# # First version of a fused gated linear-attention layer and five-matrix FFN, written as a hand-synchronised four-stage software pipeline over sixteen 512-token blocks

A Trainium2 kernel in raw Bass, reviewed for correctness before it was run.

## The reference

~~~python
import numpy as np
import jax
import jax.numpy as jnp
def _softmax(x, axis=-1):
    return jax.nn.softmax(x, axis=axis)
def _gelu(x):
    return jax.nn.gelu(x, approximate=True)
def _silu(x):
    return jax.nn.silu(x)
def _sigmoid(x):
    return jax.nn.sigmoid(x)
def _layernorm(x, axis=-1, eps=1e-05):
    m = jnp.mean(x, axis=axis, keepdims=True)
    v = jnp.var(x, axis=axis, keepdims=True)
    return (x - m) / jnp.sqrt(v + eps)
def _scatter_add(tgt, idx, src, axis=0):
    return tgt.at[idx].add(src)
def _segment_sum(src, seg, n):
    return jax.ops.segment_sum(src, seg, n)
kernel_name = 'mk_seq_postln_d1_jaxref_r8_9f75f5'
def setup_inputs(seed: int=0):
    np.random.seed(seed)
    _w = jnp.asarray
    def _L0_attn_setup():
        import jax, jax.numpy as jnp
        import numpy as np
        B, S, D, H = (4, 256, 128, 16)
        HD = D // H
        LB = 0.0
        EPS = 1e-05
        key = jax.random.key(seed)
        ks = jax.random.split(key, 8)
        s = 1.0 / np.sqrt(D)
        W = lambda k: jax.random.normal(k, (D, D), jnp.float32) * s
        return {'x': jax.random.normal(ks[0], (B, S, D), jnp.float32), 'Wq': W(ks[1]), 'Wk': W(ks[2]), 'Wv': W(ks[3]), 'Wf': W(ks[4]), 'bf': jnp.zeros((D,), jnp.float32), 'Wg': W(ks[5]), 'Wout': W(ks[6]), 'gamma': jnp.ones((D,), jnp.float32), 'beta': jnp.zeros((D,), jnp.float32)}
    _L0_attn_in = _L0_attn_setup()
    def _L0_ffn_setup():
        import jax, jax.numpy as jnp
        import numpy as np
        D_IN, D_HID = (128, 512)
        def _ternary(key, shape):
            return jax.random.randint(key, shape, -1, 2).astype(jnp.float32)
        def _tlin(x, w, s):
            return jnp.einsum('bsi,oi->bso', x, w) * s
        key = jax.random.key(seed)
        ks = jax.random.split(key, 12)
        inv = lambda fan: 1.0 / np.sqrt(fan).astype(np.float32)
        return {'x': jax.random.normal(ks[0], (4, 256, D_IN), dtype=jnp.float32), 'w1_w': _ternary(ks[1], (D_HID, D_IN)), 'w1_s': jax.random.uniform(ks[2], (D_HID,), dtype=jnp.float32) * inv(D_IN), 'w2_w': _ternary(ks[3], (D_HID, D_IN)), 'w2_s': jax.random.uniform(ks[4], (D_HID,), dtype=jnp.float32) * inv(D_IN), 'h1_w': _ternary(ks[5], (D_HID, D_HID)), 'h1_s': jax.random.uniform(ks[6], (D_HID,), dtype=jnp.float32) * inv(D_HID), 'h2_w': _ternary(ks[7], (D_HID, D_HID)), 'h2_s': jax.random.uniform(ks[8], (D_HID,), dtype=jnp.float32) * inv(D_HID), 'w3_w': _ternary(ks[9], (D_IN, D_HID)), 'w3_s': jax.random.uniform(ks[10], (D_IN,), dtype=jnp.float32) * inv(D_HID)}
    _L0_ffn_in = _L0_ffn_setup()
    _d = {'L0_attn_x': _L0_attn_in['x'], 'L0_attn_Wq': _L0_attn_in['Wq'], 'L0_attn_Wk': _L0_attn_in['Wk'], 'L0_attn_Wv': _L0_attn_in['Wv'], 'L0_attn_Wf': _L0_attn_in['Wf'], 'L0_attn_bf': _L0_attn_in['bf'], 'L0_attn_Wg': _L0_attn_in['Wg'], 'L0_attn_Wout': _L0_attn_in['Wout'], 'L0_attn_gamma': _L0_attn_in['gamma'], 'L0_attn_beta': _L0_attn_in['beta'], 'L0_ffn_w1_w': _L0_ffn_in['w1_w'], 'L0_ffn_w1_s': _L0_ffn_in['w1_s'], 'L0_ffn_w2_w': _L0_ffn_in['w2_w'], 'L0_ffn_w2_s': _L0_ffn_in['w2_s'], 'L0_ffn_h1_w': _L0_ffn_in['h1_w'], 'L0_ffn_h1_s': _L0_ffn_in['h1_s'], 'L0_ffn_h2_w': _L0_ffn_in['h2_w'], 'L0_ffn_h2_s': _L0_ffn_in['h2_s'], 'L0_ffn_w3_w': _L0_ffn_in['w3_w'], 'L0_ffn_w3_s': _L0_ffn_in['w3_s']}
    _x0 = _d['L0_attn_x']
    _d['L0_attn_x'] = jax.random.normal(jax.random.fold_in(jax.random.key(seed), 1), (8, 1024, 128), dtype=_x0.dtype)
    del _x0
    return _d
def reference(L0_attn_x, L0_attn_Wq, L0_attn_Wk, L0_attn_Wv, L0_attn_Wf, L0_attn_bf, L0_attn_Wg, L0_attn_Wout, L0_attn_gamma, L0_attn_beta, L0_ffn_w1_w, L0_ffn_w1_s, L0_ffn_w2_w, L0_ffn_w2_s, L0_ffn_h1_w, L0_ffn_h1_s, L0_ffn_h2_w, L0_ffn_h2_s, L0_ffn_w3_w, L0_ffn_w3_s):
    def _L0_attn_ref(x, Wq, Wk, Wv, Wf, bf, Wg, Wout, gamma, beta):
        import jax, jax.numpy as jnp
        import numpy as np
        B, S, D, H = (4, 256, 128, 16)
        HD = D // H
        LB = 0.0
        EPS = 1e-05
        b, s, d = x.shape
        q = (x @ Wq).reshape(b, s, H, HD)
        k = (x @ Wk).reshape(b, s, H, HD)
        v = (x @ Wv).reshape(b, s, H, HD)
        fg = jax.nn.sigmoid(x @ Wf + bf).reshape(b, s, H, HD)
        fg = LB + (1.0 - LB) * fg
        qs, ks_, vs, gs = (jnp.moveaxis(t, 1, 0) for t in (q, k, v, fg))
        def step(state, inp):
            qt, kt, vt, gt = inp
            state = state * gt[..., None] + vt[..., None] * kt[..., None, :]
            out_t = jnp.einsum('bhij,bhj->bhi', state, qt)
            return (state, out_t)
        state0 = jnp.zeros((b, H, HD, HD), x.dtype)
        _, outs = jax.lax.scan(step, state0, (qs, ks_, vs, gs))
        out = jnp.moveaxis(outs, 0, 1).reshape(b, s, d)
        mu = out.mean(-1, keepdims=True)
        var = out.var(-1, keepdims=True)
        out = (out - mu) * jax.lax.rsqrt(var + EPS) * gamma + beta
        out = out * jax.nn.silu(x @ Wg)
        return out @ Wout
    def _L0_ffn_ref(x, w1_w, w1_s, w2_w, w2_s, h1_w, h1_s, h2_w, h2_s, w3_w, w3_s):
        import jax, jax.numpy as jnp
        import numpy as np
        D_IN, D_HID = (128, 512)
        def _ternary(key, shape):
            return jax.random.randint(key, shape, -1, 2).astype(jnp.float32)
        def _tlin(x, w, s):
            return jnp.einsum('bsi,oi->bso', x, w) * s
        h = jax.nn.silu(_tlin(x, w1_w, w1_s)) * _tlin(x, w2_w, w2_s)
        h = jax.nn.gelu(_tlin(h, h1_w, h1_s), approximate=False)
        h = jax.nn.gelu(_tlin(h, h2_w, h2_s), approximate=False)
        return _tlin(h, w3_w, w3_s)
    x = L0_attn_x
    x = _layernorm(x + _L0_attn_ref(x, L0_attn_Wq, L0_attn_Wk, L0_attn_Wv, L0_attn_Wf, L0_attn_bf, L0_attn_Wg, L0_attn_Wout, L0_attn_gamma, L0_attn_beta), axis=-1)
    x = _layernorm(x + _L0_ffn_ref(x, L0_ffn_w1_w, L0_ffn_w1_s, L0_ffn_w2_w, L0_ffn_w2_s, L0_ffn_h1_w, L0_ffn_h1_s, L0_ffn_h2_w, L0_ffn_h2_s, L0_ffn_w3_w, L0_ffn_w3_s), axis=-1)
    return x
_drawn_inputs = setup_inputs
def setup_inputs(seed=0):
    import zlib
    import numpy as np
    out = dict(_drawn_inputs(seed))
    spreads = {'L0_attn_bf': (0.0, 0.445), 'L0_attn_gamma': (1.0, 0.2), 'L0_attn_beta': (0.0, 0.1)}
    factors = {'L0_ffn_w1_w': 8.0,
     'L0_ffn_w1_s': 8.0,
     'L0_ffn_w2_w': 8.0,
     'L0_ffn_w2_s': 8.0,
     'L0_ffn_h1_w': 8.0,
     'L0_ffn_h1_s': 8.0,
     'L0_ffn_h2_w': 8.0,
     'L0_ffn_h2_s': 8.0,
     'L0_ffn_w3_w': 8.0,
     'L0_ffn_w3_s': 8.0}
    for name, (base, spread) in spreads.items():
        noise = np.random.default_rng([zlib.crc32(name.encode()), seed]).standard_normal(out[name].shape)
        drawn = base * np.exp(spread * noise) if base else spread * noise
        out[name] = jnp.asarray(drawn.astype(out[name].dtype))
    for name, factor in factors.items():
        out[name] = (out[name] * factor).astype(out[name].dtype)
    return out
~~~

## The kernel

A first version; none has passed the check yet.

The kernel runs both layers in one program, 512 tokens at a time, with four blocks in flight at lags 0 to 3. Four head steps are unrolled, a register loop covers twelve steps in pairs, and three tail steps drain the pipeline. Each compute producer of the pipeline owns a semaphore seeded so that one formula, block number plus 3, serves head, loop and tail alike. The recurrence runs as vector scans over K rows broadcast through DRAM, and the FFN uses float32r high and low parts whose weight-low products are skipped when a run-time flag shows they are zero.

~~~python
def build_program(nc, x_d, wproj_d, wffn_d, w3_d, cols_d, ident_d, out_d):
    from contextlib import ExitStack
    import concourse.mybir as mybir
    from concourse.alu_op_type import AluOpType as ALU
    f32, f32r, i32 = mybir.dt.float32, mybir.dt.float32r, mybir.dt.int32
    ACT = mybir.ActivationFunctionType
    AX = mybir.AxisListType
    B, S, D = x_d.shape
    P = 128
    HD = 8
    T = 512
    NC_ = T // P
    NB = B * S // T
    PER_SEQ = S // T
    HID = w3_d.shape[1] // D * P
    NH = HID // P
    EPS = 1e-5
    assert D == P and PER_SEQ == 2 and NB % 2 == 0
    xb = x_d.rearrange("b (u c p) d -> (b u) p c d", c=NC_, p=P)
    ob = out_d.rearrange("b (u c p) d -> (b u) p c d", c=NC_, p=P)
    bounce = nc.dram_tensor("qk_bounce", (2, 2, P, T), f32, kind="Internal").ap()
    ctx = ExitStack()
    with ctx:
        def sb(name, shape, dt=f32):
            return ctx.enter_context(nc.sbuf_tensor(name, shape, dt))
        NPROJ = wproj_d.shape[1] // D
        wproj = sb("wproj", [P, NPROJ, D])
        WQ, WK, WV, WF, WG, WO = (wproj[:, n, :] for n in range(NPROJ))
        NW = wffn_d.shape[1]
        whi = sb("whi", [P, NW], f32r)
        wlo = sb("wlo", [P, NW], f32r)
        w3 = sb("w3", [P, NH, D])
        ident = sb("ident", [P, P])
        cols = sb("cols", [P, cols_d.shape[1]])
        BF, GAMMA, BETA, S3 = (cols[:, n:n + 1] for n in range(4))
        S1, S2, SH1, SH2 = (lambda t, a=4 + a * NH: cols[:, a + t:a + t + 1] for a in range(4))
        half_bf = sb("half_bf", [P, 1])
        eps4 = sb("eps4", [P, NC_])
        mhalf4 = sb("mhalf4", [P, NC_])
        low_max = sb("low_max", [P, 1])
        low_any = sb("low_any", [P, 1])
        ones_col = sb("ones_col", [P, 1])
        flag = sb("flag", [1, 1], i32)
        x_in = [sb(f"x_in{p}", [P, NC_, D]) for p in range(2)]
        x_res = [sb(f"x_res{p}", [P, NC_, D]) for p in range(2)]
        xT = sb("xT", [P, T])
        qk = sb("qk", [P, 2, T])
        KJ = [sb(f"KJ{p}", [P, HD, T]) for p in range(2)]
        QJ = [sb(f"QJ{p}", [P, HD, T]) for p in range(2)]
        v = [sb(f"v{p}", [P, T]) for p in range(2)]
        g = [sb(f"g{p}", [P, T]) for p in range(2)]
        gate = [sb(f"gate{p}", [P, T]) for p in range(2)]
        carry = sb("carry", [P, HD])
        o = sb("o", [P, T])
        o_norm = sb("o_norm", [P, NC_, D])
        y = sb("y", [P, T])
        x1 = [sb(f"x1_{p}", [P, NC_, D]) for p in range(2)]
        x1hi = sb("x1hi", [P, T], f32r)
        x1lo = sb("x1lo", [P, T], f32r)
        h = sb("h", [P, NH, T])
        h1hi = sb("h1hi", [P, NH, T], f32r)
        h1lo = sb("h1lo", [P, NH, T], f32r)
        h2hi = sb("h2hi", [P, NH, T], f32r)
        h2lo = sb("h2lo", [P, NH, T], f32r)
        h3 = sb("h3", [P, NH, T])
        z = sb("z", [P, T])
        res = [sb(f"res{p}", [P, NC_, D]) for p in range(2)]
        stats = {k: sb(f"stats_{k}", [P, NC_, 6]) for k in "o12"}
        mv = {k: sb(f"mv_{k}", [P, NC_, 2]) for k in "o12"}
        rstd = {k: sb(f"rstd_{k}", [P, NC_]) for k in "o12"}
        F = [ctx.enter_context(nc.psum_tensor(f"F{b}", [P, T], f32)) for b in range(4)]
        G = [ctx.enter_context(nc.psum_tensor(f"G{b}", [P, T], f32)) for b in range(4)]
        (ps_oT, ps_yT, ps_att, ps_w3, ps_xT, ps_x1T, ps_q, ps_k, ps_zT, ps_gate, ps_v, ps_f) = (
            G[n % 4] for n in range(12))
        weights_have_low_parts = True
        regs = {}
        class Block_:
            def __init__(self, off, i=None):
                self.off, self.i = off, i
            def __sub__(self, d):
                return Block_(self.off - d, self.i)
            def __add__(self, d):
                return Block_(self.off + d, self.i)
            @property
            def parity(self):
                return self.off % 2
            def number(self):
                return self.off if self.i is None else self.i * 2 + self.off
            def scaled(self, eng, by_pair, const):
                if self.i is None:
                    return const
                key = (id(eng), by_pair, const)
                if key not in regs:
                    regs[key] = eng.snap(self.i * by_pair + const)
                return regs[key]
        every_event = []
        class Event:
            def __init__(self, name, owner):
                self.sem = ctx.enter_context(nc.semaphore(name))
                self.owner = owner
                every_event.append(self)
            def seed(self, eng):
                eng.sem_inc(self.sem, 2)
            def on(self, instruction, block=None):
                instruction.then_inc(self.sem, 1)
            def wait(self, eng, block):
                eng.wait_ge(self.sem, block.scaled(eng, 2, block.off + 3))
        class DmaEvent:
            def __init__(self, name, owner):
                self.sems = [ctx.enter_context(nc.semaphore(f"{name}{p}")) for p in range(2)]
                self.owner = owner
                every_event.append(self)
            def seed(self, eng):
                for s in self.sems:
                    eng.sem_inc(s, 16)
            def on(self, instruction, block):
                instruction.then_inc(self.sems[block.parity], 16)
            def wait(self, eng, block):
                eng.wait_ge(self.sems[block.parity], block.scaled(eng, 16, 16 * (block.off // 2 + 2)))
        def events(owner, names):
            return [Event(n, owner) for n in names.split()]
        PE, DV, AC, PO, SP = "tensor", "vector", "scalar", "gpsimd", "sync"
        ld_in, ld_res, st_qk, ld_K, ld_Q, st_out = (
            DmaEvent(n, SP) for n in ("ld_in", "ld_res", "st_qk", "ld_K", "ld_Q", "st_out"))
        pe_xT, pe_q, pe_k, pe_v, pe_f, pe_g, pe_oT, pe_yT, pe_att, pe_x1T, pe_w3, pe_zT = events(
            PE, "pe_xT pe_q pe_k pe_v pe_f pe_g pe_oT pe_yT pe_att pe_x1T pe_w3 pe_zT")
        pe_up = events(PE, " ".join(f"pe_up{t}" for t in range(NH)))
        pe_h1 = events(PE, " ".join(f"pe_h1_{t}" for t in range(NH)))
        pe_h2 = events(PE, " ".join(f"pe_h2_{t}" for t in range(NH)))
        ac_xT, ac_q, ac_k, ac_v, ac_f, ac_gate, ac_y, ac_x1hi, ac_z = events(
            AC, "ac_xT ac_q ac_k ac_v ac_f ac_gate ac_y ac_x1hi ac_z")
        ac_silu = events(AC, " ".join(f"ac_silu{t}" for t in range(NH)))
        ac_h1hi = events(AC, " ".join(f"ac_h1hi{t}" for t in range(NH)))
        ac_h2 = events(AC, " ".join(f"ac_h2_{t}" for t in range(NH)))
        ac_h2hi = events(AC, " ".join(f"ac_h2hi{t}" for t in range(NH)))
        ac_h3 = events(AC, " ".join(f"ac_h3_{t}" for t in range(NH)))
        dv_g, dv_o, dv_y, dv_r1, dv_x1lo, dv_r2, dv_carry = events(DV, "dv_g dv_o dv_y dv_r1 dv_x1lo dv_r2 dv_carry")
        NPAIR = HD // 2
        dv_kv = events(DV, " ".join(f"dv_kv{t}" for t in range(NPAIR)))
        dv_scan = events(DV, " ".join(f"dv_scan{t}" for t in range(NPAIR)))
        dv_qs = events(DV, " ".join(f"dv_qs{t}" for t in range(NPAIR)))
        dv_add = events(DV, " ".join(f"dv_add{t}" for t in range(NPAIR)))
        dv_h = events(DV, " ".join(f"dv_h{t}" for t in range(NH)))
        dv_st = dict(zip("o12", events(DV, "dv_st_o dv_st_1 dv_st_2")))
        dv_mv = dict(zip("o12", events(DV, "dv_mv_o dv_mv_1 dv_mv_2")))
        dv_n = dict(zip("o12", events(DV, "dv_norm_o dv_norm_1 dv_norm_2")))
        po_ve = dict(zip("o12", events(PO, "po_ve_o po_ve_1 po_ve_2")))
        po_rstd = dict(zip("o12", events(PO, "po_rstd_o po_rstd_1 po_rstd_2")))
        po_h1lo = events(PO, " ".join(f"po_h1lo{t}" for t in range(NH)))
        po_h2lo = events(PO, " ".join(f"po_h2lo{t}" for t in range(NH)))
        setup = {k: ctx.enter_context(nc.semaphore(f"setup_{k}")) for k in ("dma", "raw", "hi", "lo", "dve", "pe", "flag", "pool")}
        def queue_step(blk, first=0, last=NB - 1):
            q_ = []
            def at(engine, lag, fn):
                if blk.i is not None or first <= blk.off - lag <= last:
                    q_.append((engine, lag, fn))
            def load_x(e, n):
                pe_xT.wait(e, n - 2)
                ld_in.on(e.dma_start(x_in[n.parity][:], xb[n.number()]), n)
            def load_res(e, n):
                dv_n["1"].wait(e, n - 2)
                ld_res.on(e.dma_start(x_res[n.parity][:], xb[n.number()]), n)
            def transpose4(e, out, src, wait_by=None):
                for c in range(NC_):
                    last = e.transpose(out[:, c * P:(c + 1) * P], src[:, c * P:(c + 1) * P], ident[:])
                return last
            def ln_stats(key, src, ready):
                def fn(e, n):
                    ready(e, n)
                    po_rstd[key].wait(e, n - 1)
                    for c in range(NC_):
                        last = e.bn_stats(stats[key][:, c, :], src(n)[:, c * P:(c + 1) * P])
                    dv_st[key].on(last)
                    dv_st[key].wait(e, n)
                    for c in range(NC_):
                        last = e.bn_aggr(mv[key][:, c, :], stats[key][:, c, :])
                    dv_mv[key].on(last)
                return fn
            def ln_rstd(key):
                def fn(e, n):
                    dv_mv[key].wait(e, n)
                    dv_n[key].wait(e, n - 1)
                    po_ve[key].on(e.tensor_tensor(rstd[key][:], mv[key][:, :, 1], eps4[:], ALU.add))
                    po_ve[key].wait(e, n)
                    po_rstd[key].on(e.tensor_tensor(rstd[key][:], rstd[key][:], mhalf4[:], ALU.pow))
                return fn
            def ln_norm(key, src, dst, free):
                def fn(e, n):
                    po_rstd[key].wait(e, n)
                    free(e, n)
                    for c in range(NC_):
                        last = e.tensor_scalar(dst(n)[:, c * P:(c + 1) * P], src(n)[:, c * P:(c + 1) * P],
                                               mv[key][:, c, 0:1], rstd[key][:, c:c + 1], ALU.subtract, ALU.mult)
                    dv_n[key].on(last)
                return fn
            def flat(t):
                return t[:].rearrange("p c d -> p (c d)")
            def mm_split(e, out, tiles):
                for n_, (cs, ahi, alo, ready) in enumerate(tiles):
                    ready()
                    e.matmul(out, whi[:, cs], ahi, start=n_ == 0, stop=False)
                    if weights_have_low_parts:
                        e.matmul(out, wlo[:, cs], ahi, start=False, stop=False)
                        e.matmul(out, wlo[:, cs], alo, start=False, stop=False)
                    last = e.matmul(out, whi[:, cs], alo, start=False, stop=n_ == len(tiles) - 1)
                return last
            def up_cols(which, t):
                return slice(which * HID + t * P, which * HID + (t + 1) * P)
            def mid_cols(which, k, t):
                a = 2 * HID + which * NH * HID + k * HID + t * P
                return slice(a, a + P)
            def oT(e, n):
                dv_o.wait(e, n)
                dv_r2.wait(e, n - 2)
                pe_oT.on(transpose4(e, ps_oT, o))
            at(PE, 2, oT)
            at(DV, 2, ln_stats("o", lambda n: ps_oT, lambda e, n: pe_oT.wait(e, n)))
            at(PO, 2, ln_rstd("o"))
            def gate_scale(e, n):
                ac_f.wait(e, n)
                dv_g.on(e.tensor_scalar(g[n.parity][:], g[n.parity][:], 0.5, 0.5, ALU.mult, ALU.add))
            def kv(p):
                def fn(e, n):
                    if p == 0:
                        ld_K.wait(e, n)
                        ac_v.wait(e, n)
                    K = KJ[n.parity][:, 2 * p:2 * p + 2, :]
                    vb = v[n.parity][:].unsqueeze(1).broadcast_to([P, 2, T])
                    dv_kv[p].on(e.tensor_tensor(K, K, vb, ALU.mult))
                return fn
            def scan(p):
                def fn(e, n):
                    if p == 0:
                        dv_g.wait(e, n)
                    dv_kv[p].wait(e, n)
                    if n.parity:
                        if p == 0:
                            dv_carry.wait(e, n - 1)
                    for j in (2 * p, 2 * p + 1):
                        K = KJ[n.parity][:, j, :]
                        init = carry[:, j:j + 1] if n.parity else 0.0
                        last = e.tensor_tensor_scan(K, g[n.parity][:], K, init, ALU.mult, ALU.add)
                    dv_scan[p].on(last)
                return fn
            def qs(p):
                def fn(e, n):
                    if p == 0:
                        ld_Q.wait(e, n)
                    dv_scan[p].wait(e, n)
                    Q = QJ[n.parity][:, 2 * p:2 * p + 2, :]
                    dv_qs[p].on(e.tensor_tensor(Q, Q, KJ[n.parity][:, 2 * p:2 * p + 2, :], ALU.mult))
                    if p == NPAIR - 1 and not n.parity:
                        dv_carry.on(e.tensor_copy(carry[:], KJ[0][:, :, T - 1]))
                    elif p == NPAIR - 1:
                        dv_carry.on(e.tensor_copy(carry[:], KJ[1][:, :, T - 1]))
                return fn
            def add(p):
                def fn(e, n):
                    Q = QJ[n.parity]
                    dv_qs[p].wait(e, n)
                    if p > 1:
                        dv_add[p - 1].wait(e, n)
                    dv_add[p].on(e.tensor_tensor(Q[:, 0:2, :], Q[:, 0:2, :], Q[:, 2 * p:2 * p + 2, :], ALU.add))
                return fn
            def add_last(e, n):
                Q = QJ[n.parity]
                dv_add[NPAIR - 1].wait(e, n)
                pe_oT.wait(e, n - 1)
                dv_o.on(e.tensor_tensor(o[:], Q[:, 0, :], Q[:, 1, :], ALU.add))
            at(DV, 1, gate_scale)
            at(DV, 1, kv(0))
            at(DV, 2, ln_norm("o", lambda n: ps_oT, lambda n: flat(o_norm), lambda e, n: pe_yT.wait(e, n - 1)))
            at(DV, 1, scan(0))
            def mid(which, t, hi, lo, hi_ev, lo_ev, out_ev, bank_free):
                def fn(e, n):
                    bank_free(e, n)
                    def ready(k):
                        def w():
                            if t == 0:
                                hi_ev[k].wait(e, n)
                                lo_ev[k].wait(e, n)
                        return w
                    tiles = [(mid_cols(which, k, t), hi[:, k, :], lo[:, k, :], ready(k)) for k in range(NH)]
                    out_ev[t].on(mm_split(e, F[t][:], tiles))
                return fn
            def h3_act(t):
                def fn(e, n):
                    pe_h2[t].wait(e, n)
                    if t == 0:
                        pe_w3.wait(e, n - 1)
                    ac_h3[t].on(e.activation(h3[:, t, :], F[t][:], ACT.Gelu, scale=SH2(t)))
                return fn
            def h2_mm(t):
                return mid(1, t, h2hi, h2lo, ac_h2hi, po_h2lo, pe_h2, lambda e, n: ac_h2[t].wait(e, n))
            for t in range(3):
                at(PE, 3, h2_mm(t))
                at(AC, 3, h3_act(t))
            def yT(e, n):
                dv_n["o"].wait(e, n)
                ac_gate.wait(e, n + 1)
                pe_yT.on(transpose4(e, ps_yT, flat(o_norm)))
            def y_affine(e, n):
                pe_yT.wait(e, n)
                pe_att.wait(e, n - 1)
                ac_y.on(e.activation(y[:], ps_yT[:], ACT.Identity, bias=BETA, scale=GAMMA))
            def y_gate(e, n):
                ac_y.wait(e, n)
                ac_gate.wait(e, n)
                dv_y.on(e.tensor_tensor(y[:], y[:], gate[n.parity][:], ALU.mult))
            at(PE, 2, yT)
            at(AC, 2, y_affine)
            at(DV, 1, qs(0))
            at(DV, 2, y_gate)
            at(DV, 1, kv(1))
            at(DV, 1, scan(1))
            at(PE, 3, h2_mm(3))
            at(AC, 3, h3_act(3))
            def att(e, n):
                dv_y.wait(e, n)
                ac_v.wait(e, n + 1)
                for c in range(NC_):
                    last = e.matmul(ps_att[:, c * P:(c + 1) * P], y[:, c * P:(c + 1) * P], WO, start=True, stop=True)
                pe_att.on(last)
            def r1(e, n):
                pe_att.wait(e, n)
                ld_res.wait(e, n)
                X = flat(x_res[n.parity])
                dv_r1.on(e.tensor_tensor(X, ps_att[:], X, ALU.add))
            at(PE, 2, att)
            at(DV, 2, r1)
            at(DV, 2, ln_stats("1", lambda n: flat(x_res[n.parity]), lambda e, n: dv_r1.wait(e, n)))
            at(PO, 2, ln_rstd("1"))
            def w3_mm(e, n):
                ac_f.wait(e, n + 2)
                for k in range(NH):
                    ac_h3[k].wait(e, n)
                    last = e.matmul(ps_w3[:], w3[:, k, :], h3[:, k, :], start=k == 0, stop=k == NH - 1)
                pe_w3.on(last)
            def z_scale(e, n):
                pe_w3.wait(e, n)
                pe_zT.wait(e, n - 1)
                ac_z.on(e.activation(z[:], ps_w3[:], ACT.Copy, scale=S3))
            at(PE, 3, w3_mm)
            at(DV, 1, qs(1))
            at(DV, 2, ln_norm("1", lambda n: flat(x_res[n.parity]), lambda n: flat(x1[n.parity]),
                              lambda e, n: dv_r2.wait(e, n - 2)))
            at(DV, 1, add(1))
            at(SP, 0, load_x)
            at(SP, 1, load_res)
            def xT_mm(e, n):
                ld_in.wait(e, n)
                dv_n["o"].wait(e, n - 2)
                pe_xT.on(transpose4(e, ps_xT, flat(x_in[n.parity])))
            def xT_copy(e, n):
                pe_xT.wait(e, n)
                pe_f.wait(e, n - 1)
                ac_xT.on(e.activation(xT[:], ps_xT[:], ACT.Copy))
            at(PE, 0, xT_mm)
            at(AC, 0, xT_copy)
            def x1T(e, n):
                dv_n["1"].wait(e, n)
                ac_y.wait(e, n)
                pe_x1T.on(transpose4(e, ps_x1T, flat(x1[n.parity])))
            def x1_hi(e, n):
                pe_x1T.wait(e, n)
                pe_up[NH - 1].wait(e, n - 1)
                ac_x1hi.on(e.activation(x1hi[:], ps_x1T[:], ACT.Copy))
            def x1_lo(e, n):
                ac_x1hi.wait(e, n)
                dv_x1lo.on(e.tensor_tensor(x1lo[:], ps_x1T[:], x1hi[:].bitcast(f32), ALU.subtract))
            at(PE, 2, x1T)
            at(AC, 2, x1_hi)
            at(DV, 2, x1_lo)
            at(AC, 3, z_scale)
            def project(W, bank, done, bank_free, lag_free):
                def fn(e, n):
                    ac_xT.wait(e, n)
                    bank_free.wait(e, n - lag_free)
                    done.on(e.matmul(bank[:], W, xT[:], start=True, stop=True))
                return fn
            at(PE, 0, project(WQ, ps_q, pe_q, dv_r1, 2))
            at(PE, 0, project(WK, ps_k, pe_k, ac_z, 3))
            def q_copy(e, n):
                pe_q.wait(e, n)
                st_qk.wait(e, n - 1)
                ac_q.on(e.activation(qk[:, 0, :], ps_q[:], ACT.Copy))
            def k_copy(e, n):
                pe_k.wait(e, n)
                ac_k.on(e.activation(qk[:, 1, :], ps_k[:], ACT.Copy))
            at(AC, 0, q_copy)
            at(AC, 0, k_copy)
            def send_qk(e, n):
                ac_q.wait(e, n)
                ac_k.wait(e, n)
                ld_K.wait(e, n - 2)
                ld_Q.wait(e, n - 2)
                st_qk.on(e.dma_start(bounce[n.parity].rearrange("a p t -> p a t"), qk[:]), n)
            def fetch(which, dst, ev):
                def fn(e, n):
                    if which:
                        st_qk.wait(e, n)
                        dv_o.wait(e, n - 2)
                    src = bounce[n.parity, which].rearrange("(h j) t -> h (j t)", j=HD)
                    src = src.unsqueeze(1).broadcast_to([P // HD, HD, HD * T])
                    ev.on(e.dma_start(dst[n.parity][:].rearrange("p j t -> p (j t)"), src), n)
                return fn
            at(SP, 0, send_qk)
            at(SP, 0, fetch(1, KJ, ld_K))
            at(SP, 0, fetch(0, QJ, ld_Q))
            def zT(e, n):
                ac_z.wait(e, n)
                ac_xT.wait(e, n + 3)
                pe_zT.on(transpose4(e, ps_zT, z))
            def r2(e, n):
                pe_zT.wait(e, n)
                st_out.wait(e, n - 2)
                dv_r2.on(e.tensor_tensor(flat(res[n.parity]), ps_zT[:], flat(x1[n.parity]), ALU.add))
            at(PE, 3, zT)
            at(DV, 3, r2)
            at(DV, 3, ln_stats("2", lambda n: flat(res[n.parity]), lambda e, n: dv_r2.wait(e, n)))
            at(PO, 3, ln_rstd("2"))
            at(DV, 1, kv(2))
            at(DV, 1, scan(2))
            def up(t):
                def fn(e, n):
                    if t < 2:
                        ac_h3[2 * t + 1].wait(e, n - 1)
                    else:
                        dv_h[t - 2].wait(e, n)
                    def ready():
                        if t == 0:
                            ac_x1hi.wait(e, n)
                            dv_x1lo.wait(e, n)
                    for which in range(2):
                        last = mm_split(e, F[2 * (t % 2) + which][:],
                                        [(up_cols(which, t), x1hi[:], x1lo[:], ready)])
                    pe_up[t].on(last)
                return fn
            def silu(t):
                def fn(e, n):
                    pe_up[t].wait(e, n)
                    po_h2lo[t].wait(e, n - 1)
                    ac_silu[t].on(e.activation(h[:, t, :], F[2 * (t % 2)][:], ACT.Silu, scale=S1(t)))
                return fn
            def h_mul(t):
                def fn(e, n):
                    ac_silu[t].wait(e, n)
                    dv_h[t].on(e.scalar_tensor_tensor(h[:, t, :], F[2 * (t % 2) + 1][:], S2(t), h[:, t, :], ALU.mult, ALU.mult))
                return fn
            def hi(t, src_ev, dst, ev, read_ev):
                def fn(e, n):
                    src_ev[t].wait(e, n)
                    if t == 0:
                        read_ev[NH - 1].wait(e, n - 1)
                    ev[t].on(e.activation(dst[:, t, :], h[:, t, :], ACT.Copy))
                return fn
            def lo(t, hi_ev, hi_, dst, ev):
                def fn(e, n):
                    hi_ev[t].wait(e, n)
                    ev[t].on(e.tensor_tensor(dst[:, t, :], h[:, t, :], hi_[:, t, :].bitcast(f32), ALU.subtract))
                return fn
            for t in range(NH):
                at(PE, 2, up(t))
                at(AC, 2, silu(t))
                at(DV, 2, h_mul(t))
                if t:
                    at(AC, 2, hi(t - 1, dv_h, h1hi, ac_h1hi, pe_h1))
                    at(PO, 2, lo(t - 1, ac_h1hi, h1hi, h1lo, po_h1lo))
                if t == 1:
                    at(DV, 3, ln_norm("2", lambda n: flat(res[n.parity]), lambda n: flat(res[n.parity]), lambda e, n: None))
            at(AC, 2, hi(NH - 1, dv_h, h1hi, ac_h1hi, pe_h1))
            at(PO, 2, lo(NH - 1, ac_h1hi, h1hi, h1lo, po_h1lo))
            def store(e, n):
                dv_n["2"].wait(e, n)
                st_out.on(e.dma_start(ob[n.number()], res[n.parity][:]), n)
            at(SP, 3, store)
            def project_gate(e, n):
                ac_x1hi.wait(e, n - 2)
                dv_x1lo.wait(e, n - 2)
                pe_g.on(e.matmul(ps_gate[:], WG, xT[:], start=True, stop=True))
            at(PE, 0, project_gate)
            at(PE, 0, project(WV, ps_v, pe_v, ac_q, 0))
            def gate_silu(e, n):
                pe_g.wait(e, n)
                dv_y.wait(e, n - 2)
                ac_gate.on(e.activation(gate[n.parity][:], ps_gate[:], ACT.Silu))
            def v_copy(e, n):
                pe_v.wait(e, n)
                dv_kv[NPAIR - 1].wait(e, n - 2)
                ac_v.on(e.activation(v[n.parity][:], ps_v[:], ACT.Copy))
            at(AC, 0, gate_silu)
            at(AC, 0, v_copy)
            at(DV, 1, qs(2))
            at(DV, 1, add(2))
            at(DV, 1, kv(3))
            at(DV, 1, scan(3))
            def h2_act(t):
                def fn(e, n):
                    pe_h1[t].wait(e, n)
                    po_h1lo[t].wait(e, n)
                    ac_h2[t].on(e.activation(h[:, t, :], F[t][:], ACT.Gelu, scale=SH1(t)))
                return fn
            def h1_mm(t):
                return mid(0, t, h1hi, h1lo, ac_h1hi, po_h1lo, pe_h1, lambda e, n: dv_h[2 + t // 2].wait(e, n))
            for t in range(NH):
                at(PE, 2, h1_mm(t))
                at(AC, 2, h2_act(t))
                at(AC, 2, hi(t, ac_h2, h2hi, ac_h2hi, pe_h2))
                at(PO, 2, lo(t, ac_h2hi, h2hi, h2lo, po_h2lo))
            at(PE, 0, project(WF, ps_f, pe_f, ac_k, 0))
            def f_tanh(e, n):
                pe_f.wait(e, n)
                dv_scan[NPAIR - 1].wait(e, n - 2)
                ac_f.on(e.activation(g[n.parity][:], ps_f[:], ACT.Tanh, bias=half_bf[:], scale=0.5))
            at(AC, 0, f_tanh)
            at(DV, 1, qs(3))
            at(DV, 1, add(3))
            at(DV, 1, add_last)
            return blk.off, q_
        LAG = 3
        HEAD = LAG + 1
        PAIRS = (NB - HEAD) // 2
        heads = [queue_step(Block_(s)) for s in range(HEAD)]
        body = [queue_step(Block_(HEAD + u, True)) for u in range(2)]
        tails = [queue_step(Block_(s)) for s in range(NB, NB + LAG)]
        def run(engine, eng):
            def emit(queue, i):
                off, items = queue
                for who, lag, fn in items:
                    if who == engine:
                        fn(eng, Block_(off - lag, i))
            for q_ in heads:
                emit(q_, None)
            with eng.Fori(0, PAIRS) as i:
                regs.clear()
                for q_ in body:
                    emit(q_, i)
            regs.clear()
            for q_ in tails:
                emit(q_, None)
        def seed(engine, eng):
            for ev in every_event:
                if ev.owner == engine:
                    ev.seed(eng)
        block = ctx.enter_context(nc.Block())
        @block.sync
        def _(e):
            seed(SP, e)
            e.dma_start(ident[:], ident_d).then_inc(setup["dma"], 16)
            e.dma_start(wproj[:].rearrange("p a b -> p (a b)"), wproj_d).then_inc(setup["dma"], 16)
            e.dma_start(cols[:], cols_d).then_inc(setup["dma"], 16)
            e.dma_start(w3[:].rearrange("p a b -> p (a b)"), w3_d).then_inc(setup["dma"], 16)
            run(SP, e)
            for p in range(2):
                st_out.wait(e, Block_(NB - 1 - p))
                st_qk.wait(e, Block_(NB - 1 - p))
        @block.gpsimd
        def _(e):
            seed(PO, e)
            e.wait_ge(setup["dve"], 5)
            run(PO, e)
        @block.scalar
        def _(e):
            seed(AC, e)
            e.dma_start(QJ[1][:].rearrange("p j t -> p (j t)"), wffn_d[:, 0:HD * T]).then_inc(setup["raw"], 16)
            e.dma_start(KJ[1][:, 0:2, :].rearrange("p j t -> p (j t)"), wffn_d[:, HD * T:NW]).then_inc(setup["raw"], 16)
            e.wait_ge(setup["dma"], 64)
            e.wait_ge(setup["dve"], 5)
            run(AC, e)
        @block.vector
        def _(e):
            seed(DV, e)
            e.memset(eps4[:], EPS).then_inc(setup["dve"], 1)
            e.memset(mhalf4[:], -0.5).then_inc(setup["dve"], 1)
            e.memset(ones_col[:], 1.0).then_inc(setup["dve"], 1)
            e.memset(carry[:], 0.0).then_inc(setup["dve"], 1)
            e.wait_ge(setup["dma"], 64)
            e.tensor_scalar(half_bf[:], BF, 0.5, None, ALU.mult).then_inc(setup["dve"], 1)
            e.wait_ge(setup["raw"], 32)
            parts = [(QJ[1][:].rearrange("p j t -> p (j t)"), slice(0, HD * T)),
                     (KJ[1][:, 0:2, :].rearrange("p j t -> p (j t)"), slice(HD * T, NW))]
            for raw, cs in parts:
                e.tensor_copy(whi[:, cs], raw).then_inc(setup["hi"], 1)
            e.wait_ge(setup["hi"], 2)
            for raw, cs in parts:
                e.tensor_tensor(wlo[:, cs], raw, whi[:, cs].bitcast(f32), ALU.subtract).then_inc(setup["lo"], 1)
            e.wait_ge(setup["lo"], 2)
            e.tensor_reduce(low_max[:], wlo[:].bitcast(f32), AX.X, ALU.max, apply_absolute_value=True).then_inc(setup["lo"], 1)
            e.wait_ge(setup["lo"], 3)
            e.tensor_scalar(low_any[:], low_max[:], 0.0, None, ALU.is_gt).then_inc(setup["lo"], 1)
            e.wait_ge(setup["pe"], 1)
            e.tensor_copy(flag[:], F[0][0:1, 0:1]).then_inc(setup["flag"], 1)
            run(DV, e)
        @block.tensor
        def _(e):
            seed(PE, e)
            e.wait_ge(setup["dma"], 64)
            e.wait_ge(setup["lo"], 4)
            e.wait_ge(setup["dve"], 3)
            e.matmul(F[0][0:1, 0:1], low_any[:], ones_col[:], start=True, stop=True).then_inc(setup["pe"], 1)
            e.wait_ge(setup["flag"], 1)
            n_low = e.value_load(flag[0:1, 0:1], min_val=0, max_val=P)
            nonlocal weights_have_low_parts
            with e.If(n_low != 0):
                weights_have_low_parts = True
                run(PE, e)
            with e.Else():
                weights_have_low_parts = False
                run(PE, e)
_INS = ["x", "wproj", "wffn", "w3", "cols", "ident"]
def kernel(L0_attn_x, L0_attn_Wq, L0_attn_Wk, L0_attn_Wv, L0_attn_Wf, L0_attn_bf, L0_attn_Wg, L0_attn_Wout,
           L0_attn_gamma, L0_attn_beta, L0_ffn_w1_w, L0_ffn_w1_s, L0_ffn_w2_w, L0_ffn_w2_s, L0_ffn_h1_w,
           L0_ffn_h1_s, L0_ffn_h2_w, L0_ffn_h2_s, L0_ffn_w3_w, L0_ffn_w3_s):
    import numpy as np
    import concourse.bacc as bacc
    from concourse import mybir
    from concourse.bass_utils import run_bass_kernel_spmd
    def rows(w):
        w = np.asarray(w)
        return w.T.reshape(-1, 128, w.shape[0]).transpose(1, 0, 2).reshape(128, -1)
    def column(s):
        return np.asarray(s).reshape(-1, 128).T
    arrays = {
        "x": np.asarray(L0_attn_x),
        "wproj": np.concatenate([np.asarray(w) for w in (L0_attn_Wq, L0_attn_Wk, L0_attn_Wv, L0_attn_Wf, L0_attn_Wg, L0_attn_Wout)], axis=1),
        "wffn": np.concatenate([rows(w) for w in (L0_ffn_w1_w, L0_ffn_w2_w, L0_ffn_h1_w, L0_ffn_h2_w)], axis=1),
        "w3": rows(L0_ffn_w3_w),
        "cols": np.concatenate([column(s) for s in (L0_attn_bf, L0_attn_gamma, L0_attn_beta, L0_ffn_w3_s,
                                                    L0_ffn_w1_s, L0_ffn_w2_s, L0_ffn_h1_s, L0_ffn_h2_s)], axis=1),
        "ident": np.eye(128, dtype=np.float32),
    }
    arrays = {f"in_{n}": np.ascontiguousarray(a) for n, a in arrays.items()}
    nc = bacc.Bacc("TRN2", target_bir_lowering=False, num_devices=1)
    args = [nc.dram_tensor(f"in_{n}", arrays[f"in_{n}"].shape, mybir.dt.float32, kind="ExternalInput").ap() for n in _INS]
    out = nc.dram_tensor("out", arrays["in_x"].shape, mybir.dt.float32, kind="ExternalOutput").ap()
    build_program(nc, *args, out)
    result = run_bass_kernel_spmd(nc, [arrays], core_ids=[0])
    return result.results[0]["out"]
~~~

## The check

The check is the build for the chip, then a run in the instruction-level simulator with its race detector on. The run must end, and the outputs must be finite and agree with the reference within bounds. The ways it can end:

A. it passes
B. a data race: two accesses to the same memory (SBUF, PSUM or DRAM) that nothing orders, a PSUM bank conflict among them
C. a semaphore race: a wait that different increments can meet, or an increment or clear that is not ordered with a wait and can change what the wait sees
D. deadlock or hang: instructions wait on each other for ever, whether the build finds the cycle, the simulator stops, or the run times out
E. NaN or inf turns up in an output or on the way
F. wrong values: finite, but they differ from the reference by more than the check allows
G. a read of memory that was never written or still holds another tile's data, or an access out of bounds
H. the build refuses the kernel: no space, an operand or instruction that the hardware rules do not allow, or a check of the builder such as low-precision accumulation
I. the chip stops the program with an error

## The review, before the run

**Space and setup.** The SBUF tensors add up to about 209,200 bytes per partition, under the roughly 208 KiB (212,992 bytes) that the Trainium skill's SBUF page gives as usable. F and G take all eight PSUM banks. About 123 semaphores are allocated, below the 256 on the core, of which some are reserved. The raw weights staged in `QJ[1]` and `KJ[1]` are read by VectorE before `setup["lo"]` reaches 4. TensorE waits for that count, and the first fetch into those buffers depends on TensorE's output through `ac_q`, `ac_k` and `st_qk`. This is safe.

**G banks in steady state, at step b.**
- G0 holds oT(b-2), xT(b), zT(b-3). The handovers are `dv_n["o"].wait(e, n - 2)`, `ac_xT.wait(e, n + 3)` and `dv_r2.wait(e, n - 2)`.
- G1 holds yT, x1T, gate, guarded by `ac_gate.wait(e, n + 1)`, `ac_y` and `ac_x1hi`/`dv_x1lo`.
- G2 holds att, q, v, guarded by `ac_v.wait(e, n + 1)`, `dv_r1` and `ac_q`.
- G3 holds w3, k, f, guarded by `ac_f.wait(e, n + 2)`, `ac_z` and `ac_k`.

Every handover is ordered while all stages run.

**F banks.** `up` waits for `ac_h3` or `dv_h[t - 2]`, `h1_mm` for `dv_h[2 + t // 2]`, and `h2_mm` for `ac_h2[t]`. ScalarE and VectorE read different banks of a pair. This is safe.

**SBUF reuse.** `qk` is guarded by `st_qk(n-1)`, `bounce` by `ld_K`/`ld_Q(n-2)`, and KJ and QJ by `dv_o(n-2)`. `v`, `g`, `gate`, `y`, `z`, `h`, `h3`, the high/low pairs and `res` each have a wait on their last reader, direct or through another event. VectorE's own read-after-write pairs carry waits (`dv_kv`, `dv_scan`, `dv_qs`, `dv_add`, `dv_st`). No race found.

**DMA semaphores.** There is one per parity, seeded with 16, and block n waits for 16·(n//2+2). No two transfers on one semaphore overlap. The seed makes the first use nonzero, which the Trainium skill's DMA page advises against, so a builder objection is possible.

**Order inside a step.** The five queues were walked for a steady step. Every wait points to an earlier position or to the previous step, so there is no cycle in the head or the loop.

**Counts at the tail.** This is the place that deserves the least trust. An event is seeded with 2 and incremented once per block, so after 16 blocks it stands at 18. Block n is awaited as `block.off + 3`, so block 15 needs 18 and block 16 would need 19. In the loop the largest value is reached at i = 5, u = 1: zT has n = 12 + 2·5/2·0 in step 15, that is n = 12, and waits for `ac_xT` of block 15, which is 18. That is met.

The tail steps are 16, 17 and 18. `at` drops lag-0 work there because `first <= blk.off - lag <= last` fails, so `xT_copy`, `gate_silu`, `v_copy` and `f_tanh` never run for block 16. The lagged work still runs with its forward waits, and `scaled` returns the constant without a clamp.

- Step 16, n = 14: `yT` and `att` need block 15, value 18, which is met.
- Step 16, n = 13: `w3_mm` needs `ac_f` of block 15, value 18, which is met.
- Step 16, n = 13: `zT` executes `ac_xT.wait(e, n + 3)`, which asks for block 16, value 19. `ac_xT` stops at 18.

No instruction adds the missing increment, so TensorE stops at this `zT`. Then `r2(13)` waits for `pe_zT`, and the other engines and the final `st_out.wait` stall behind it. Steps 17 and 18 repeat the pattern in `yT`, `att`, `w3_mm` and `zT`. Both arms of `e.If(n_low != 0)` emit the same tail, so the flag does not matter.

**Numerics and layout.** The K/Q broadcast, the scan recurrence, the tanh form of the sigmoid, the carry reset on even blocks and the transposes match the reference. Weights of 0 and ±8 should leave zero low parts. The remaining build doubts are the `[16, 8, 4096]` source against the `[128, 4096]` destination in `fetch`, and `ALU.pow` on GpSimd.

Chances: A 1%, B 3%, C 3%, D 83%, E 1%, F 1%, G 1%, H 6%, I 1%.

Forecast: D

## The result

The version deadlocked.

~~~text
DeadlockException: Deadlock detected!
simulate(): machine quiescent with 13 timeline(s) still parked — deadlock:
  core 0 I-1575: parked on SemWait { wait: SyncWait { sync_type: semaphore, id: 123, ant_name: Some("pe_zT"), wait_mode: sem_ge_imm, wait_value: Some(16), wait_reg: None }, receive_overhead_ns: 11 }
  core 0 I-204: parked on SemWait { wait: SyncWait { sync_type: semaphore, id: 200, ant_name: Some("dv_norm_2"), wait_mode: sem_ge_imm, wait_value: Some(16), wait_reg: None }, receive_overhead_ns: 0 }
  core 0 I-377: parked on SemWait { wait: SyncWait { sync_type: semaphore, id: 197, ant_name: Some("dv_mv_2"), wait_mode: sem_ge_imm, wait_value: Some(16), wait_reg: None }, receive_overhead_ns: 8 }
  core 0 I-4066: parked on DeviceAcquire { device: Engine { engine: PE, component: WAIT_STAGE }, role: OTHER, parts: DeviceParts { mask: 65535, mode: 0 } }
  core 0 I-4066: parked on SemWait { wait: SyncWait { sync_type: semaphore, id: 136, ant_name: Some("ac_xT"), wait_mode: sem_ge_imm, wait_value: Some(19), wait_reg: None }, receive_overhead_ns: 29 }
  core 0 I-4067: parked on DeviceAcquire { device: Engine { engine: PE, component: WAIT_STAGE }, role: OTHER, parts: DeviceParts { mask: 65535, mode: 0 } }
  core 0 I-4068: parked on DeviceAcquire { device: Engine { engine: PE, component: WAIT_STAGE }, role: OTHER, parts: DeviceParts { mask: 65535, mode: 0 } }
  core 0 I-4069: parked on DeviceAcquire { device: Engine { engine: PE, component: WAIT_STAGE }, role: OTHER, parts: DeviceParts { mask: 65535, mode: 0 } }
  core 0 I-4072: parked on DeviceAcquire { device: Engine { engine: PE, component: WAIT_STAGE }, role: OTHER, parts: DeviceParts { mask: 65535, mode: 0 } }
  core 0 I-844: parked on SemWait { wait: SyncWait { sync_type: semaphore, id: 124, ant_name: Some("pe_up0"), wait_mode: sem_ge_imm, wait_value: Some(17), wait_reg: None }, receive_overhead_ns: 4 }
  The program has branches, so an instruction said to be still to come may never run.
  Core 0: PE is stuck at I-4066 (Matmult, kernel.py:165): ac_xT (Sem136) is 18 and must be >= 19. Everything found on this core that adds to it has run; ACT I-758 (Activation, kernel.py:357) is the last in program order.
  Core 0: SP is stuck at I-204 (DMACopy, kernel.py:475): dv_norm_2 (Sem200) is 15 and must be >= 16. DVE I-1600 (TensorScalarPtr, kernel.py:192) would add 1, but comes 19 instructions after I-1575, where DVE is stuck; 2 more instructions would add to it.
[cut]
~~~

## The repair

A later version passed the same check. Against the failing version:

~~~diff
--- before.py
+++ after.py
@@ -117,6 +117,10 @@
                 instruction.then_inc(self.sems[block.parity], 16)
             def wait(self, eng, block):
                 eng.wait_ge(self.sems[block.parity], block.scaled(eng, 16, 16 * (block.off // 2 + 2)))
+        def bank_read(eng, *readers):
+            for event, blk in readers:
+                if blk.i is not None or 0 <= blk.off < NB:
+                    return event.wait(eng, blk)
         def events(owner, names):
             return [Event(n, owner) for n in names.split()]
         PE, DV, AC, PO, SP = "tensor", "vector", "scalar", "gpsimd", "sync"
@@ -148,6 +152,7 @@
         po_rstd = dict(zip("o12", events(PO, "po_rstd_o po_rstd_1 po_rstd_2")))
         po_h1lo = events(PO, " ".join(f"po_h1lo{t}" for t in range(NH)))
         po_h2lo = events(PO, " ".join(f"po_h2lo{t}" for t in range(NH)))
+        waited = ctx.enter_context(nc.semaphore("waited"))
         setup = {k: ctx.enter_context(nc.semaphore(f"setup_{k}")) for k in ("dma", "raw", "hi", "lo", "dve", "pe", "flag", "pool")}
         def queue_step(blk, first=0, last=NB - 1):
             q_ = []
@@ -172,6 +177,7 @@
                         last = e.bn_stats(stats[key][:, c, :], src(n)[:, c * P:(c + 1) * P])
                     dv_st[key].on(last)
                     dv_st[key].wait(e, n)
+                    e.sem_inc(waited, 1)
                     for c in range(NC_):
                         last = e.bn_aggr(mv[key][:, c, :], stats[key][:, c, :])
                     dv_mv[key].on(last)
@@ -211,7 +217,7 @@
                 return slice(a, a + P)
             def oT(e, n):
                 dv_o.wait(e, n)
-                dv_r2.wait(e, n - 2)
+                bank_read(e, (dv_r2, n - 2), (ac_xT, n + 1), (dv_n["o"], n - 1))
                 pe_oT.on(transpose4(e, ps_oT, o))
             at(PE, 2, oT)
             at(DV, 2, ln_stats("o", lambda n: ps_oT, lambda e, n: pe_oT.wait(e, n)))
@@ -297,7 +303,7 @@
                 at(AC, 3, h3_act(t))
             def yT(e, n):
                 dv_n["o"].wait(e, n)
-                ac_gate.wait(e, n + 1)
+                bank_read(e, (ac_gate, n + 1), (dv_x1lo, n - 1))
                 pe_yT.on(transpose4(e, ps_yT, flat(o_norm)))
             def y_affine(e, n):
                 pe_yT.wait(e, n)
@@ -317,7 +323,7 @@
             at(AC, 3, h3_act(3))
             def att(e, n):
                 dv_y.wait(e, n)
-                ac_v.wait(e, n + 1)
+                bank_read(e, (ac_v, n + 1), (dv_r1, n - 1))
                 for c in range(NC_):
                     last = e.matmul(ps_att[:, c * P:(c + 1) * P], y[:, c * P:(c + 1) * P], WO, start=True, stop=True)
                 pe_att.on(last)
@@ -331,7 +337,7 @@
             at(DV, 2, ln_stats("1", lambda n: flat(x_res[n.parity]), lambda e, n: dv_r1.wait(e, n)))
             at(PO, 2, ln_rstd("1"))
             def w3_mm(e, n):
-                ac_f.wait(e, n + 2)
+                bank_read(e, (ac_f, n + 2), (ac_z, n - 1))
                 for k in range(NH):
                     ac_h3[k].wait(e, n)
                     last = e.matmul(ps_w3[:], w3[:, k, :], h3[:, k, :], start=k == 0, stop=k == NH - 1)
@@ -349,7 +355,7 @@
             at(SP, 1, load_res)
             def xT_mm(e, n):
                 ld_in.wait(e, n)
-                dv_n["o"].wait(e, n - 2)
+                bank_read(e, (dv_n["o"], n - 2), (dv_r2, n - 4), (ac_xT, n - 1))
                 pe_xT.on(transpose4(e, ps_xT, flat(x_in[n.parity])))
             def xT_copy(e, n):
                 pe_xT.wait(e, n)
@@ -359,7 +365,7 @@
             at(AC, 0, xT_copy)
             def x1T(e, n):
                 dv_n["1"].wait(e, n)
-                ac_y.wait(e, n)
+                bank_read(e, (ac_y, n))
                 pe_x1T.on(transpose4(e, ps_x1T, flat(x1[n.parity])))
             def x1_hi(e, n):
                 pe_x1T.wait(e, n)
@@ -372,14 +378,14 @@
             at(AC, 2, x1_hi)
             at(DV, 2, x1_lo)
             at(AC, 3, z_scale)
-            def project(W, bank, done, bank_free, lag_free):
+            def project(W, bank, done, *readers):
                 def fn(e, n):
                     ac_xT.wait(e, n)
-                    bank_free.wait(e, n - lag_free)
+                    bank_read(e, *((event, n - lag) for event, lag in readers))
                     done.on(e.matmul(bank[:], W, xT[:], start=True, stop=True))
                 return fn
-            at(PE, 0, project(WQ, ps_q, pe_q, dv_r1, 2))
-            at(PE, 0, project(WK, ps_k, pe_k, ac_z, 3))
+            at(PE, 0, project(WQ, ps_q, pe_q, (dv_r1, 2), (ac_v, 1)))
+            at(PE, 0, project(WK, ps_k, pe_k, (ac_z, 3), (ac_f, 1)))
             def q_copy(e, n):
                 pe_q.wait(e, n)
                 st_qk.wait(e, n - 1)
@@ -409,7 +415,7 @@
             at(SP, 0, fetch(0, QJ, ld_Q))
             def zT(e, n):
                 ac_z.wait(e, n)
-                ac_xT.wait(e, n + 3)
+                bank_read(e, (ac_xT, n + 3), (dv_n["o"], n + 1), (dv_r2, n - 1))
                 pe_zT.on(transpose4(e, ps_zT, z))
             def r2(e, n):
                 pe_zT.wait(e, n)
@@ -474,12 +480,8 @@
                 dv_n["2"].wait(e, n)
                 st_out.on(e.dma_start(ob[n.number()], res[n.parity][:]), n)
             at(SP, 3, store)
-            def project_gate(e, n):
-                ac_x1hi.wait(e, n - 2)
-                dv_x1lo.wait(e, n - 2)
-                pe_g.on(e.matmul(ps_gate[:], WG, xT[:], start=True, stop=True))
-            at(PE, 0, project_gate)
-            at(PE, 0, project(WV, ps_v, pe_v, ac_q, 0))
+            at(PE, 0, project(WG, ps_gate, pe_g, (dv_x1lo, 2), (ac_gate, 1)))
+            at(PE, 0, project(WV, ps_v, pe_v, (ac_q, 0)))
             def gate_silu(e, n):
                 pe_g.wait(e, n)
                 dv_y.wait(e, n - 2)
@@ -507,7 +509,7 @@
                 at(AC, 2, h2_act(t))
                 at(AC, 2, hi(t, ac_h2, h2hi, ac_h2hi, pe_h2))
                 at(PO, 2, lo(t, ac_h2hi, h2hi, h2lo, po_h2lo))
-            at(PE, 0, project(WF, ps_f, pe_f, ac_k, 0))
+            at(PE, 0, project(WF, ps_f, pe_f, (ac_k, 0)))
             def f_tanh(e, n):
                 pe_f.wait(e, n)
                 dv_scan[NPAIR - 1].wait(e, n - 2)
~~~

## Which parts matter

Each of these was run through the same check:

- only the part of the repair at lines 120 to 151 (from `def events(owner, names):`) of the failing version: deadlocked, as before
- the repair without its part at lines 175 to 214 (from `for c in range(NC_):`) of the failing version: passed the check
- the repair without its part at lines 300 to 320 (from `ac_gate.wait(e, n + 1)`) of the failing version: deadlocked, as before
- the repair without its part at lines 334 to 352 (from `ac_f.wait(e, n + 2)`) of the failing version: deadlocked, as before

## Why

The fault is a set of waits on work from later blocks that the drain steps never issue. `Event.seed` gives each semaphore 2, each block adds 1, and `wait` asks for `block.off + 3`. Sixteen blocks, 0 to 15, leave an event at 18, which is exactly what a wait for block 15 needs. A wait for block 16 needs 19.

`at` filters instructions by `first <= blk.off - lag <= last`. In tail steps 16, 17 and 18 all lag-0 work is therefore dropped, including `xT_copy`. Lag-2 work still runs in steps 16 and 17 and lag-3 work in all three, and their waits on future blocks are not filtered.

On TensorE the first wait that cannot be met is in step 16, where `zT` has n = 13. `ac_xT.wait(e, n + 3)` asks for block 16, value 19. The last increment in ScalarE's order is `xT_copy` of block 15, one step earlier, which brings `ac_xT` to 18. No instruction holds the missing increment. The message says the same: PE stuck at kernel.py:165, the `e.transpose` line, with "ac_xT (Sem136) is 18 and must be >= 19", everything that adds to it having run.

The other parked engines fit step 16:
- VectorE waits for `pe_zT` 16, which is `r2` of block 13. PE's increment for it belongs to the stuck `zT`.
- GpSimd waits for `dv_mv_2` 16 and SP for `dv_norm_2` 16, both block 13. VectorE's increments for them come after its stuck `r2`.
- ScalarE waits for `pe_up0` 17, block 14. In PE's order that `up(0)` comes after `zT`.

The same defect sits in three more places. In step 17 `yT` of block 15 asks for `ac_gate` of block 16, `att` for `ac_v` of block 16, and `w3_mm` of block 14 for `ac_f` of block 16. Each asks for 19 where 18 is the ceiling.

The cure is `bank_read`, used at these four sites. It waits on the first listed reader whose block lies in `0 <= blk.off < NB`, and inside the loop on the first one listed. In the drain it falls back to the bank's actual last reader:
- `zT` of blocks 13 and 14 waits for `dv_n["o"]` of blocks 14 and 15; `zT` of block 15 waits for `dv_r2` of block 14.
- `yT` of block 15 waits for `dv_x1lo` of block 14.
- `att` of block 15 waits for `dv_r1` of block 14.
- `w3_mm` of blocks 14 and 15 waits for `ac_z` of blocks 13 and 14.

The bank handover stays ordered, so this cures the fault rather than silencing the check.

The runs agree. The part at lines 120 to 151, which adds the helper and `waited` but no call, still deadlocked. Leaving out lines 300 to 320 (`yT`, `att`) or 334 to 352 (`w3_mm`, `xT_mm`) still deadlocked. Within the second pair the count blames `w3_mm`, because the wait replaced in `xT_mm` was on an earlier block, n - 2; the two were not run apart, nor were `yT` and `att`. The `zT` hunk was not left out alone (not run), but the message names its wait.

Leaving out lines 175 to 214 passed. The `sem_inc` on `waited` and the new `oT` wait are therefore not needed for the pass. The `x1T` change is the same wait rewritten. The `project` changes replace waits on the same block or earlier ones and cannot supply the missing increment. Whether their added head-step waits matter otherwise is not run.

Both arms of `e.If` emit the same waits in the tail; the evidence does not settle where the partial repairs stopped.

## On a chip

A chip would hang too, because TensorE waits for an increment that no instruction in the program makes; the Trainium skill's page on debugging hangs lists an unsatisfiable semaphore wait as a cause of kernel hangs. This rests on the code and that page; no chip run is shown.

## The review in hindsight

The review was right in letter and place. The deciding step was to leave the steady state and evaluate the forward waits in the tail: "`ac_xT.wait(e, n + 3)`, which asks for block 16, value 19. `ac_xT` stops at 18." The tool printed those two numbers, and VectorE stalled at `r2(13)` as foretold; SP stalled behind it at the `store` of block 13, before the final `st_out.wait`. The review also named `yT`, `att` and `w3_mm` as the same defect in later steps, and the runs without those parts of the repair deadlocked.

One flaw is in the arithmetic shown for the last loop step. "n = 12 + 2·5/2·0" is not a formula the code contains; `number()` gives 5·2 + 5 = 15, and lag 3 makes it 12. The conclusion drawn from it, a wait for 18 that is met, is correct.

The build doubts about the seeded DMA semaphores, the shapes in `fetch` and `ALU.pow` on GpSimd did not come true. The simulator reached the drain, and the later version passed with those lines unchanged.

## What to carry to other kernels

When a software pipeline reuses one stage list for fill, steady state and drain, compare every wait on a later block (n + k) with the final value its semaphore can reach. A filter that drops instructions for blocks that do not exist must not leave waits aimed at those blocks that ask for more than the final value the semaphore can reach. Where such a wait guards a bank, find what really read the bank last, on every engine that reads it, and order the write after that. Check all sites of the pattern: here, repairing some and leaving others still deadlocked.
